# A change to a kernel

A Trainium2 kernel in raw Bass. Each change is traced through the code before it is run; then its result is given, and at the end why.

## The inputs

From the reference program:

~~~python
kernel_name = 'mk_cond_resid_d4_seqx_r4_a94a6c'
~~~

The reference program's inputs, by name, type and shape:

~~~text
x: float32 [4, 512, 256]
cond_8: float32 [4, 8]
L0_cond_skill_gate: float32 [8, 256, 1024]
L0_cond_skill_up: float32 [8, 256, 1024]
L0_cond_skill_down: float32 [8, 1024, 256]
L0_cond_shared_gate: float32 [256, 1024]
L0_cond_shared_up: float32 [256, 1024]
L0_cond_shared_down: float32 [1024, 256]
L1_cond_W_up: float32 [8, 512, 256]
L1_cond_b_up: float32 [8, 512]
L1_cond_W_gate: float32 [8, 512, 256]
L1_cond_b_gate: float32 [8, 512]
L1_cond_W_down: float32 [8, 256, 512]
L1_cond_b_down: float32 [8, 256]
L2_cond_weight: float32 [8, 256, 256]
L2_cond_mask: float32 [256, 256]
L2_cond_bias: float32 [256]
L3_cond_W_base: float32 [256, 256]
L3_cond_b_base: float32 [256]
L3_cond_As: float32 [8, 16, 256]
L3_cond_Bs: float32 [8, 256, 16]
~~~

## The kernel

This version passes the check below. Parts that the changes do not touch are left out, as marked.

~~~python
import numpy as np
import concourse.bass as bass
from concourse import mybir
from contextlib import ExitStack
F32 = mybir.dt.float32
F32R = mybir.dt.float32r
I32 = mybir.dt.int32
U32 = mybir.dt.uint32
ALU = mybir.AluOpType
ACT = mybir.ActivationFunctionType
AX = mybir.AxisListType
P = 128
B, S, D = 4, 512, 256
E = 8
# ... lines 15 to 17 left out
KD = D // P
NQ = S // P
MLP_CHUNKS = I0 // P
C1 = H1 // P
RAW_SLOTS = 3
W_SLOTS = 4
# ... lines 24 to 32 stand in the diff
OWN = (SHARED + 2 * MLP_CHUNKS, SHARED + 2 * MLP_CHUNKS, 2 * MLP_CHUNKS, 2 * MLP_CHUNKS)
FIRST_JOINT = {0: SHARED, 2: 0}
UNITS = {b: MLP_CHUNKS - c for b, c in FIRST_JOINT.items()}
# ... lines 36 to 38 left out
PRODUCTS, COPIES, SUMS, PARTS = 7, 3, 4, 3
SPLIT_AHEAD = 2
WARM = 6
FILL = 2
# ... lines 43 to 101 left out
def splits_done(b, i):
    return OWN_BEFORE[b] + i + 1
# ... lines 104 to 115 stand in the diff
    return order.index(what) + 1 - (b == 0)
def skill_of(b, i):
# ... lines 118 to 126 left out
def raw_slot(j):
    return (j - 1) % RAW_SLOTS
# ... lines 129 to 136 left out
    earlier = [(b2, i2) for b2, i2 in IN_ORDER[:IN_ORDER.index((b, i))] if SLOTS[b2][i2] == SLOTS[b][i]]
    return earlier[-1] if earlier else None
X_LAST = 4 * JOINT + KD
def build(nc, t):
    ctx = ExitStack()
    with ctx:
        def sb(name, shape, dt=F32):
            return ctx.enter_context(nc.sbuf_tensor(name, shape, dt))
        def sem(name):
            return ctx.enter_context(nc.semaphore(name))
        raw = sb("raw", [P, RAW_SLOTS, KIND, 2 * P])
# ... lines 148 to 152 left out
        x_nat = early[:, :].rearrange("p (b q d) -> p b q d", b=B, q=NQ)
        w2_raw = early[:, :].rearrange("p (g k d) -> p g (k d)", g=E, k=KD)
        x_hi = sb("x_hi", [P, KD, B * S], F32R)
# ... lines 156 to 167 left out
        a2 = sb("a2", [P, KD * D])
# ... lines 169 to 186 left out
        sums = sb("sums", [P, SUMS, P])
# ... lines 188 to 209 left out
        ident = sb("ident", [P, P])
        ones = sb("ones", [B, P])
        logits = sb("logits", [B, E])
        top_l = sb("top_l", [B, 8])
        arg_l = sb("arg_l", [B, 8], U32)
# ... lines 215 to 219 left out
        top_p = sb("top_p", [B, 8])
        arg_p = sb("arg_p", [B, 8], U32)
        pick = sb("pick", [B, PICK])
        wsum = sb("wsum", [B, 1])
        wrec = sb("wrec", [B, 1])
        wnorm = sb("wnorm", [B, 2])
# ... lines 226 to 234 stand in the diff
        bias1 = sb("bias1", [P, 2 * C1 + KD])
# ... lines 236 to 241 stand in the diff
        bank_b = [ctx.enter_context(nc.psum_tensor(f"bank_b{n}", [P, S], F32)) for n in range(2)]
        out0 = ctx.enter_context(nc.psum_tensor("out0", [P, KD, S], F32))
        tail = ctx.enter_context(nc.psum_tensor("tail", [P, KD, S], F32))
        raw_in = [sem(f"raw_in{s}") for s in range(RAW_SLOTS)]
        second_in = sem("second_in")
        skill_in = [sem(f"skill_in{c}") for c in range(2)]
        first_down_in = [sem(f"first_down_in{c}") for c in range(2)]
        x0_in = [sem(f"x0_in{k}") for k in range(KD)]
# ... lines 250 to 268 left out
        last_stored = sem("last_stored")
        const_pool = sem("const_pool")
# ... lines 271 to 277 stand in the diff
        a_ready = sem("a_ready")
        b_ready = sem("b_ready")
# ... lines 280 to 287 left out
        tail_ready = sem("tail_ready")
        tail_free = sem("tail_free")
# ... lines 290 to 292 left out
        x_hi_ready = sem("x_hi_ready")
# ... lines 294 to 306 left out
        x0_turned = sem("x0_turned")
# ... lines 308 to 311 left out
        first_in = [sem(f"first_in{k}") for k in range(KD)]
# ... lines 313 to 363 left out
        def down_blocks(b, m):
            place = 8 + 2 * ((m + (0 if b else 1)) % 3)
            return slice(place, place + 2)
        def combined(b, x, n):
            start = (n // 2 + (0 if b else JOINT)) * S
            return x[:, n % 2, start:start + S]
        def wait(eng, semaphore, value):
            if not (isinstance(value, int) and value <= 0):
# ... lines 372 to 377 stand in the diff
            return hi[:, n], lo[:, n]
        def own_raw(b, i):
            j = piece_of("own", b, i)
            return raw[:, raw_slot(j), :, (i % 2) * P:(i % 2 + 1) * P]
# ... lines 382 to 386 left out
        def _(sp):
            def load_piece(j, gate, up, down):
                slot, (kind, b, c) = raw_slot(j), PIECE_ORDER[j]
                if j >= RAW_SLOTS:
                    kind2, b2, c2 = PIECE_ORDER[j - RAW_SLOTS]
                    if kind2 == "own":
                        sp.wait_ge(split_lo, splits_done(b2, c2 + 1))
                    else:
                        sp.wait_ge(pair_w_lo, PARTS * (PAIRED[b2] + c2 + 1 - FIRST_JOINT[b2]) + 2)
                m = c if kind == "joint" or (b < JOINT and c < SHARED) else (c - (SHARED if b < JOINT else 0)) % MLP_CHUNKS
                cols = slice(m * P, (m + 2) * P)
                if j == 1:
                    return load_by_chunk(slot, m, gate, up, down)
                for n, w in ((0, gate), (2, up)):
                    sp.dma_start(raw[:, slot, n:n + 2, :],
                                 w.rearrange("(k p) i -> p k i", p=P)[:, :, cols]).then_inc(raw_in[slot], 16)
# ... lines 403 to 406 left out
            def load_by_chunk(slot, m, gate, up, down):
                for c in range(2):
                    place, rows = slice(c * P, (c + 1) * P), slice((m + c) * P, (m + c + 1) * P)
                    for n, w in ((0, gate), (2, up)):
                        sp.dma_start(raw[:, slot, n:n + 2, place],
                                     w.rearrange("(k p) i -> p k i", p=P)[:, :, rows]).then_inc(skill_in[c], 16)
                    sp.dma_start(raw[:, slot, 4:6, place], down[rows, :].rearrange("p (j d) -> p j d", j=KD)).then_inc(skill_in[c], 16)
# ... lines 414 to 420 stand in the diff
                for q in range(4):
                    sp.dma_start(raw1[32 * q:32 * (q + 1)].rearrange("j k (n i) -> j k n i", i=32), w[q])\
                        .then_inc(w1_in, 16)
            l1_weights = ((raw_gate1, "W_gate"), (raw_down1, "W_down"), (raw_up1, "W_up"))
            x_rows = t["x"].rearrange("b (q p) d -> b p q d", q=NQ)
            def load_x(b):
                blocks = t["x"][b].rearrange("(n j) (k q i) -> q j k n i", j=32, q=4, i=32)
                for q in range(4):
                    sp.dma_start(x_landed[b][32 * q:32 * (q + 1)].rearrange("j (k n i) -> j k n i", k=KD, i=32),
                                 blocks[q]).then_inc(x_in[b], 16)
            def first_rows(k):
                rows = slice(k * P, (k + 1) * P)
                for n, w in ((0, shared[0]), (2, shared[1])):
                    sp.dma_start(raw[:, raw_slot(0), n + k, 0:P], w[rows, 0:P]).then_inc(first_in[k], 16)
# ... lines 435 to 460 stand in the diff
                own_skill = c - (SHARED if b < JOINT else 0)
                if kind == "own" and own_skill >= 0 and own_skill % MLP_CHUNKS == 0:
                    rows = skill_rows(b, own_skill // MLP_CHUNKS)
                load_piece(j, *(rows if kind == "own" and own_skill >= 0 else shared))
                if (kind, b, c) == ("own", 0, 4):
# ... lines 466 to 471 left out
                if (kind, b, c) == ("own", 1, 6):
                    sp.wait_ge(turn_f, 3 * C1)
# ... lines 474 to 477 left out
            def store_tiles(b, place, tiles, rows_ready):
                sp.wait_ge(out_ready, rows_ready)
                sp.dma_start(t["out"][b].rearrange("(q p) d -> p q d", q=NQ)[:, tiles], place[:, tiles]).then_inc(last_stored, 16)
            store_tiles(JOINT, out_sb, slice(0, 2), 2 * JOINT + 1)
            store_tiles(JOINT, out_sb, slice(2, NQ), 2 * JOINT + 3)
            for q in (0, 2):
                store_tiles(B - 1, out_last, slice(q, q + 1), 2 * JOINT + 4 + q)
            sp.wait_ge(last_stored, 96)
        @block.gpsimd
        def _(pool):
            nc.gpsimd.memset(ident[:, :], 0.0).then_inc(const_pool, 1)
# ... lines 489 to 494 stand in the diff
            for q in range(4):
                rows = slice(32 * q, 32 * (q + 1))
# ... lines 497 to 509 left out
            pool.dma_start(bias2_rows, row("L2_cond_bias").broadcast_to([P, D])).then_inc(l3_in, 16)
            pool.dma_start(bias2[:, :], t["L2_cond_bias"].rearrange("(k p) -> p k", p=P),
# ... lines 512 to 525 stand in the diff
                                   .rearrange("a (c p) -> p (a c)", p=P), allow_slow_non_contiguous=True)\
                        .then_inc(bias1_in, 16)
# ... lines 528 to 534 stand in the diff
            for k in range(KD):
                pool.dma_start(b3_nat[:, k], t["L3_cond_Bs"][:, k * P:(k + 1) * P, :].rearrange("e p r -> p e r"))\
                    .then_inc(bias_nat_in, 16)
            pool.dma_start(bias2_again, row("L2_cond_bias").broadcast_to([P, D])).then_inc(bias_nat_in, 16)
# ... lines 539 to 541 left out
            pool.dma_start(bias_all[:, 3, 0:P], u3_dram.broadcast_to([P, P])).then_inc(u3_in, 16)
# ... lines 543 to 547 left out
            pool.dma_start(bias_all[:, :, :].rearrange("p b d -> p (b d)"),
                           bias_dram.rearrange("(a b) d -> a (b d)", a=1).broadcast_to([P, B * D])).then_inc(bias_rows_in, 16)
# ... lines 550 to 556 left out
        def _(act):
            def split(b, i):
# ... lines 559 to 561 left out
                else:
                    act.wait_ge(raw_in[raw_slot(j)], raw_landed(j))
# ... lines 564 to 578 left out
                nc.scalar.activation(split_slots(b, i)[0], own_raw(b, i), ACT.Copy).then_inc(split_hi, 1)
# ... lines 580 to 589 left out
            def hidden_hi(b, n):
# ... lines 591 to 595 left out
                nc.scalar.activation(hid_hi[:, tile_of(g)], hid[:, tile_of(g)], ACT.Copy).then_inc(hid_hi_ready, 1)
            def l3_operand_hi():
                act.wait_ge(l3_in, 48)
                nc.scalar.activation(a3_hi[:, :], a3, ACT.Copy).then_inc(l3_hi, 1)
                act.wait_ge(l3_f, 1)
                for b in range(B):
                    nc.scalar.activation(b3_y_hi[:, b * D:(b + 1) * D], b3_t[:, :], ACT.Copy, scale=y_lora[:, b:b + 1]).then_inc(l3_hi, 1)
            def later_x_hi(b):
# ... lines 604 to 606 left out
                nc.scalar.activation(x_hi[:, :, b * S:(b + 1) * S], x_turned[b].rearrange("p (k s) -> p k s", k=KD), ACT.Copy)\
                    .then_inc(x_hi_ready, 1)
            def turn_chunk_hi(b, c):
                act.wait_ge(turn_f, 3 * (C1 * b + c + 1))
                nc.scalar.activation(w1_chunk(b, c)[0], turned_w, ACT.Copy).then_inc(turn_hi, 1)
# ... lines 612 to 733 left out
            def first_head():
                for i in range(UNIT_AT[0]):
# ... lines 736 to 742 left out
                    if 0 <= i - X0_COPY_AT < KD:
                        k = i - X0_COPY_AT
                        nc.scalar.activation(out_pair[:, k], tail[:, k, :], ACT.Copy).then_inc(x0_copied, 1)
# ... lines 746 to 808 left out
            def pair_rest():
                b = JOINT + 1
                for i in range(OWN[b]):
# ... lines 812 to 823 left out
                    if i == A_REST_SPLIT:
                        weights_split_hi(a2_hi, a2[:, :], (a2_step, A_STEPS * (b + 1)))
                    if i in REST_LO_AT:
                        turn_chunk_hi(b, REST_LO_AT[i])
                    if i == CA_LAST + 1:
                        weights_split_hi(ca_last_hi, spare_of(b)[:, 1, :], (tail_ready, tails_before(b) + product_of(b, "ca")))
# ... lines 830 to 847 stand in the diff
            second()
            pair_head()
# ... lines 850 to 854 left out
        def _(dve):
# ... lines 856 to 859 left out
            def hidden(b, n, weight=None, bias=None):
# ... lines 861 to 864 left out
                if bias is not None:
                    ins = nc.vector.scalar_tensor_tensor(tile, bank, bias, tile, ALU.add, ALU.mult)
                elif weight is not None:
                    ins = nc.vector.scalar_tensor_tensor(tile, bank, weight, tile, ALU.mult, ALU.mult)
                else:
                    ins = nc.vector.tensor_tensor(tile, bank, tile, ALU.mult)
                ins.then_inc(hid_ready, 1)
# ... lines 872 to 900 left out
            def beside_first_l1(c):
# ... lines 902 to 905 left out
                elif c == 2:
                    later_x_lo(2)
                    weights_split_lo(0, 2, a2_hi, a2_lo, a2[:, :])
                elif c == 3:
                    x_turn_blocks(3)
            def stage_bias1(b):
# ... lines 912 to 926 stand in the diff
                else:
                    for k in range(KD):
                        block_k = a2[:, k * D + k * P:k * D + (k + 1) * P]
                        ins = nc.vector.tensor_tensor(block_k, block_k, ident[:, :], ALU.add)
                        if k == 0:
                            ins.then_inc(a2_step, 1)
                ins.then_inc(a2_step, 1)
            def c3_sum(b):
                dve.wait_ge(tail_ready, tails_before(b) + product_of(b, "c"))
# ... lines 936 to 945 left out
            def x_sum(b):
                for k in range(KD):
                    cols = batch_cols(b)
                    nc.vector.tensor_tensor((xs if b <= JOINT else xs_last)[:, k], x_lo[:, k, cols].bitcast(F32),
                                            x_hi[:, k, cols].bitcast(F32), ALU.add).then_inc(xsum_ready, 1)
            def x1(b):
# ... lines 952 to 955 left out
                for k in range(KD):
                    nc.vector.tensor_tensor(xs[:, k], sums_of(b - 1)[:, k, :], xs[:, k], ALU.add).then_inc(xs_ready, 1)
                residual_lo(b, 0)
            def x2(b, n_last):
                dve.wait_ge(down_done, hiddens_before(b) + n_last + 1)
                for k in range(KD):
                    nc.vector.scalar_tensor_tensor(xs[:, k], spare_of(b)[:, k, :], bias1[:, 2 * C1 + k:2 * C1 + k + 1],
                                                   xs[:, k], ALU.add, ALU.add).then_inc(xs_ready, 1)
            def output_rows(b, place, sums):
                tiles = place.shape[1]
                row = bias_all[:, b - 1:b].broadcast_to([P, tiles, D])
                nc.vector.tensor_tensor(place, sums.rearrange("p (q d) -> p q d", q=tiles), row, ALU.add).then_inc(out_ready, 1)
            def output(b):
                dve.wait_ge(bias_rows_in, 16)
                dve.wait_ge(tail_ready, tails_before(b) + product_of(b, "out"))
# ... lines 971 to 973 left out
            def closing():
                b = B - 1
                rows_done = tails_before(b) + product_of(b, "out")
                for m in range(2 * C1):
# ... lines 978 to 982 left out
                    if m == 0:
                        dve.wait_ge(xsum_ready, KD * B)
                        for k, done in enumerate(((bank0_done, 1), (down_done, hiddens_before(B)))):
                            dve.wait_ge(*done)
                            nc.vector.tensor_tensor(xs_last[:, k], tail[:, k, :], xs_last[:, k], ALU.add).then_inc(xs_ready, 1)
                    if m == 1:
                        closing_lo(0, xs_last_lo, xs_last, xs_last_hi)
                    if m == C1:
                        dve.wait_ge(down_done, hiddens_before(B) + C1)
                        for k in range(KD):
                            nc.vector.scalar_tensor_tensor(xs[:, k], out0[:, k, :], bias1[:, 2 * C1 + k:2 * C1 + k + 1],
                                                           xs[:, k], ALU.add, ALU.add).then_inc(xs_ready, 1)
                    if m == C1 + 1:
                        closing_lo(KD, xs_lo, xs, xs_hi)
                    if m == 2 * C1 - 2:
                        dve.wait_ge(turn_lo, C1 * B)
                        dve.wait_ge(rows_moved, 16 * b)
                        dve.wait_ge(tail_ready, rows_done)
                        output_rows(b, out_sb[:, 0:2], out0[:, 0, :])
                dve.wait_ge(tail_ready, rows_done + 1)
                output_rows(b, out_sb[:, 2:3], out0[:, 1, 0:D])
                for n in range(2 * KD):
                    k, h = n // 2, n % 2
                    dve.wait_ge(end_down, k + 1)
                    nc.vector.scalar_tensor_tensor(half(xs_last, k, h), half(tail, k, h), bias1_last[:, 2 * C1 + k:2 * C1 + k + 1],
                                                   half(xs_last, k, h), ALU.add, ALU.add).then_inc(end_f, 1)
                for h in range(2):
# ... lines 1010 to 1013 left out
                    if h == 0:
                        dve.wait_ge(tail_ready, rows_done + 2)
# ... lines 1016 to 1023 left out
            def half(tensor, k, h):
                return tensor[:, k, h * HALF:(h + 1) * HALF]
            steps = [0]
            def chain(ins):
# ... lines 1028 to 1048 stand in the diff
            def l3_turn_blocks():
                dve.wait_ge(turn_in, 192)
                nc.vector.transpose(base_t[:, :, :].rearrange("p k d -> p (k d)"), base_raw).then_inc(l3_turn, 1)
                nc.vector.transpose(b3_t[:, :], b3_raw).then_inc(l3_turn, 1)
            def l3_parts():
                dve.wait_ge(y_in, 16 * E)
                nc.vector.tensor_scalar(y_lora[:, :], y_rows[:, :], LORA_SCALE, None, ALU.mult).then_inc(l3_f, 1)
# ... lines 1056 to 1060 left out
                nc.vector.tensor_tensor_reduce(out=u3_work, in0=a3, in1=bias2_rows, scale=1.0, scalar=0.0,
                                               op0=ALU.mult, op1=ALU.add, accum_out=u3[:, :]).then_inc(u3_done, 1)
            def bias_base():
# ... lines 1064 to 1071 left out
                chain(nc.vector.tensor_tensor(base_b[:, :], base_b[:, :], bias2[:, :], ALU.add))
                chain(nc.vector.tensor_tensor(base_b[:, :], base_b[:, :], base_sum[:, :], ALU.add))
            def bias_lora():
                dve.wait_ge(u3_in, 16)
# ... lines 1076 to 1082 stand in the diff
                                               base_b[:, :].unsqueeze(2).broadcast_to([P, KD, B]), ALU.mult, ALU.add)\
                    .then_inc(bias_cols_ready, 1)
            def l3_operand_lo():
# ... lines 1086 to 1088 left out
                for b in range(B):
                    cols = slice(b * D, (b + 1) * D)
                    dve.wait_ge(l3_hi, b + 2)
                    nc.vector.scalar_tensor_tensor(b3_y_lo[:, cols], b3_t[:, :], y_lora[:, b:b + 1], b3_y_hi[:, cols].bitcast(F32),
                                                   ALU.mult, ALU.subtract).then_inc(l3_lo, 1)
            route_steps = [0]
            def step(ins):
                route_steps[0] += 1
                ins.then_inc(route_step, 1)
                dve.wait_ge(route_step, route_steps[0])
            def route_maximum():
# ... lines 1100 to 1102 left out
                step(nc.vector.tensor_scalar(neg_max[:, :], top_l[:, 0:1], -1.0, None, ALU.mult))
            def route_top2():
                dve.wait_ge(exp_done, 1)
                step(nc.vector.reciprocal(zrec[:, :], zsum[:, :]))
                step(nc.vector.tensor_scalar(prob[:, :], expo[:, :], zrec[:, 0:1], None, ALU.mult))
# ... lines 1108 to 1125 stand in the diff
                    if i == SHARED:
                        dve.wait_ge(mine_staged, 1)
                    hidden(0, i, weight=mine[:, skill_of(0, i):skill_of(0, i) + 1] if i >= SHARED else None)
# ... lines 1129 to 1282 left out
            def pair_unit(b, m):
# ... lines 1284 to 1323 left out
                nc.vector.scalar_tensor_tensor(low_sum, low_sum, -1.0, first_copy[b], ALU.mult, ALU.mult).then_inc(pair_hid, 1)
# ... lines 1325 to 1399 left out
            nc.vector.memset(ones[:, :], 1.0).then_inc(const_dve, 1)
# ... lines 1401 to 1406 left out
                    .then_inc(split_lo, 1)
            def first_parts(k):
# ... lines 1409 to 1426 stand in the diff
            first_x_parts(1)
            dve.wait_ge(second_hi, 1)
# ... lines 1429 to 1435 stand in the diff
            second()
            pair_head()
            for m in range(UNITS[JOINT]):
# ... lines 1439 to 1442 left out
        def _(pe):
# ... lines 1444 to 1451 left out
            def gate_or_up(b, pair, half, weights, v_hi, v_lo):
                (hi, lo), n = weights, 2 * half
                bank = (bank_a, bank_b)[half][tile_of(hiddens_before(b) + pair)]
                for k in range(KD):
                    ins = product(bank[:, :], hi[:, n + k], lo[:, n + k], v_hi(k), v_lo(k), k == 0, k == KD - 1)
                ins.then_inc((a_ready, b_ready)[half], 1)
            def down(b, n, weights, banks, start, stop):
# ... lines 1459 to 1465 left out
                for j in range(KD):
                    ins = nc.tensor.matmul(banks[:, j, :], hi[:, 4 + j], hid_lo[:, tile], start=False, stop=stop)
                ins.then_inc(down_done, 1)
# ... lines 1469 to 1471 left out
            def first_gate_up():
                (hi, lo), cols = split_slots(0, 0), slice(0, S)
# ... lines 1474 to 1482 stand in the diff
                    pe.wait_ge(tail_free if k else first_x_lo, 1)
                    for (bank, n), done in zip(banks, (a_ready, b_ready)):
                        ins = nc.tensor.matmul(bank, hi[:, n + k], x_lo[:, k, cols], start=False, stop=k == KD - 1)
                        if k == KD - 1:
                            ins.then_inc(done, 1)
            def l0_gate_up(b, i):
# ... lines 1489 to 1494 left out
                gate_up(b, hidden_of(b, i), split_slots(b, i),
                        lambda k: x_hi[:, k, batch_cols(b)], lambda k: x_lo[:, k, batch_cols(b)])
# ... lines 1497 to 1503 stand in the diff
            def last_down(b):
                down(b, -1, split_slots(b - 1, OWN[b - 1] - 1), tail, False, True)
# ... lines 1506 to 1517 left out
            def l1_down(b, c, n):
                if c == 0 and b >= JOINT:
                    pe.wait_ge(weights_f, b + 1)
# ... lines 1521 to 1527 stand in the diff
                else:
                    pe.wait_ge(xs_ready, 4 * (b - 1) + 2)
                for k in range(KD):
                    rows, cols = slice(k * P, (k + 1) * P), bass.ds(b * D, D)
                    ins = product(spare_of(b)[:, 0, k * D:(k + 1) * D], a3_hi[:, rows], a3_lo[:, rows],
                                  b3_y_hi[:, cols], b3_y_lo[:, cols], True, True)
                ins.then_inc(tail_ready, 1)
            def ca_product(b):
# ... lines 1536 to 1543 left out
                for j in range(KD):
                    for k in range(KD):
                        rows = slice(k * D + j * P, k * D + (j + 1) * P)
                        cols = slice(k * D, (k + 1) * D)
                        ins = product(place[:, 1, j * D:(j + 1) * D], a2_hi[:, rows], a2_lo[:, rows],
                                      c3_hi[:, cols], c3_lo[:, cols], k == 0, k == KD - 1)
                ins.then_inc(tail_ready, 1)
            def x4_tiles(tiles, bank_of):
                for q in tiles:
                    rows = slice(q * P, (q + 1) * P)
                    for k in range(KD):
                        cols = slice(k * D, (k + 1) * D)
                        ins = product(bank_of(q), xs_hi[:, k, rows], xs_lo[:, k, rows], ca_hi[:, cols], ca_lo[:, cols],
                                      k == 0, k == KD - 1)
                return ins
            def x4(b):
                pe.wait_ge(xs_lo_ready, 4 * (b - 1) + 4)
                pe.wait_ge(weights_lo, 3 * b)
                x4_tiles(range(NQ), lambda q: spare_of(b)[:, q // 2, (q % 2) * D:(q % 2 + 1) * D]).then_inc(tail_ready, 1)
            def closing():
# ... lines 1564 to 1578 left out
                for m in range(1, 2 * C1):
                    gate_up_of(m)
                    down_of(m - 1)
                    if m == 2 * C1 - 2:
                        pe.wait_ge(xs_lo_ready, X_LAST + 2 * KD)
                        x4_tiles((0, 1), lambda q: out0[:, 0, q * D:(q + 1) * D]).then_inc(tail_ready, 1)
                x4_tiles((2,), lambda q: out0[:, 1, 0:D]).then_inc(tail_ready, 1)
# ... lines 1586 to 1588 left out
                for j in range(KD):
# ... lines 1590 to 1592 left out
                    nc.tensor.matmul(tail[:, j, :], hi[:, 4 + j], hid_lo[:, tile], start=False, stop=True).then_inc(end_down, 1)
                pe.wait_ge(out_ready, 2 * JOINT + 1)
                x4_tiles((3,), lambda q: out0[:, 0, 0:D]).then_inc(tail_ready, 1)
                banks = (bank_a[0], bank_b[0], bank_a[1], bank_b[1])
                rows = lambda q: slice(q * P, (q + 1) * P)
                def high_rows(k, h):
                    cols = slice(k * D, (k + 1) * D)
# ... lines 1600 to 1603 left out
                def low_rows(h):
                    pe.wait_ge(end_lo, KD * (h + 1))
                    for q in (2 * h, 2 * h + 1):
                        for k in range(KD):
                            ins = nc.tensor.matmul(banks[q][:, 0:D], xs_last_lo[:, k, rows(q)], ca_last_hi[:, k * D:(k + 1) * D],
                                                   start=False, stop=k == KD - 1)
                        ins.then_inc(end_rows, 1)
                high_rows(0, 0)
                high_rows(0, 1)
                high_rows(1, 0)
# ... lines 1614 to 1633 stand in the diff
                    if i == C_PLACE[0]:
                        c_product(0)
# ... lines 1636 to 1661 left out
            def pair_product_of(b0, m, k):
                start = 16 * (m % 2)
                cols = lambda x, b, j: x[:, j, b * S:(b + 1) * S]
# ... lines 1665 to 1673 left out
            def pair_down_of(b, m, n):
# ... lines 1675 to 1679 left out
                for j in range(KD):
                    ins = product((out0, tail)[n][:, j, :], w_hi_blocks[:, blocks.start + j], w_lo_blocks[:, blocks.start + j],
                                  hi, lo, m == 0 and n == 1, m + 1 == UNITS[b] and n == 0)
                ins.then_inc(pair_down, 1)
# ... lines 1684 to 1780 left out
            def fill(times):
                for _ in range(times):
                    nc.tensor.matmul(out0[:, 0, 0:P], filler, filler, start=True, stop=True)
            pe.wait_ge(warm_ready, 1)
            warm_up(WARM)
# ... lines 1786 to 1793 stand in the diff
            second()
            pair_head()
# ... lines 1796 to 1818 left out
~~~

## The check

Each version is built for the chip and then run in the instruction-level simulator with its race detector on. The run must end, and the outputs must be finite and agree with the reference within bounds. A version can fail by a data race, a semaphore race, a deadlock, NaN or inf, wrong values, a read of memory that it has not written, or a refusal by the build. The simulator fills memory that was never written with NaN and refuses most reads of bytes that still belong to an earlier tile.

## Change 1, to the kernel above

~~~diff
--- before.py
+++ after.py
@@ -24,9 +24,8 @@
 KIND = 2 * 3
 SCALE = 1.0 / 12
 LORA_SCALE = 32.0 / R
-PICK = 5 + E
+PICK = 2 + E
 HALF = S // 2
-PREPS = ["x", "route"]
 PAIRED = {0: 0, 2: 6}
 JOINT = 2
 SHARED = 2
@@ -104,12 +103,12 @@
 def highs_done(b, i):
     return splits_done(b, i) - 2
 def tails_before(b):
-    return b * 3 - 1 + len(PREPS) if b else len(PREPS)
+    return b * 3 - 1 if b else 0
 def hidden_of(b, i):
     return i + (0 if b == 0 or i <= L1_PLACE[b] else C1)
 def downs_done(b, i):
     return hiddens_before(b) + hidden_of(b, i) + 1
-ROUTE_STEPS = 13
+ROUTE_STEPS = 9
 A_STEPS = E + 3
 def product_of(b, what):
     order = ("c", "ca", "out") if b == 3 else ("c", "out", "ca") if b == 2 else ("out", "c", "ca")
@@ -226,9 +225,7 @@
         wpart = sb("wpart", [B, 2])
         warm = hid[:, 0, 0:P]
         filler = xs_hi[:, 0, 0:P]
-        pick_diag = sb("pick_diag", [B, B, PICK])
         picks = sb("picks", [P, B, PICK])
-        chosen = sb("chosen", [1, B * 3], I32)
         y_rows = sb("y_rows", [P, B])
         y_lora = sb("y_lora", [P, B])
         bias1_raw = sb("bias1_raw", [P, 2 * C1 + KD])
@@ -236,6 +233,7 @@
         bias1_last = sb("bias1_last", [P, 2 * C1 + KD])
         spare = sb("spare", [P, 3])
         mine = sb("mine", [P, PICK])
+        picks_dram = nc.dram_tensor("pick_rows", (B, PICK), F32, kind="Internal").ap()
         u3_dram = nc.dram_tensor("u3_row", (1, P), F32, kind="Internal").ap()
         bias_dram = nc.dram_tensor("bias_rows", (B, D), F32, kind="Internal").ap()
         bank_a = [ctx.enter_context(nc.psum_tensor(f"bank_a{n}", [P, S], F32)) for n in range(2)]
@@ -271,7 +269,9 @@
         const_dve = sem("const_dve")
         route_step = sem("route_step")
         exp_done = sem("exp_done")
-        chosen_ready = sem("chosen_ready")
+        share_step = sem("share_step")
+        picks_out = sem("picks_out")
+        picks_in = sem("picks_in")
         prep_step = sem("prep_step")
         split_hi = sem("split_hi")
         split_lo = sem("split_lo")
@@ -372,6 +372,10 @@
                 eng.wait_ge(semaphore, value)
         def batch_cols(b):
             return bass.ds(b * S, S)
+        def skill_index(b, n):
+            return arg_p[b:b + 1, n:n + 1].bitcast(I32)
+        def opcode_index(b):
+            return arg_l[b:b + 1, 0:1].bitcast(I32)
         weight_slots = [(res_hi, res_lo, 0), (res_hi, res_lo, 1), (w_hi, w_lo, 2), (w_hi, w_lo, 3), (w_hi, w_lo, 0), (w_hi, w_lo, 1)]
         def split_slots(b, i):
             hi, lo, n = weight_slots[SLOTS[b][i]]
@@ -414,7 +418,7 @@
             shared = [t["L0_cond_shared_" + n] for n in ("gate", "up", "down")]
             skill = [t["L0_cond_skill_" + n] for n in ("gate", "up", "down")]
             def skill_rows(b, n):
-                e = sp.value_load(chosen[0:1, 3 * b + n:3 * b + n + 1], min_val=0, max_val=E - 1)
+                e = sp.value_load(skill_index(b, n), min_val=0, max_val=E - 1)
                 return [w[bass.ds(e, 1)].rearrange("a r c -> (a r) c") for w in skill]
             def load_l1(e, raw1, name):
                 w = t["L1_cond_" + name][bass.ds(e, 1)].rearrange("a (n j) (k q i) -> q j (a k) n i", j=32, q=4, i=32)
@@ -435,26 +439,22 @@
             for k in range(KD):
                 cols = slice(k * P, (k + 1) * P)
                 sp.dma_start(x_nat[:, 0, :, cols], x_rows[0][:, :, cols]).then_inc(x0_in[k], 16)
-                if k:
-                    first_rows(k)
-            for n, w in ((0, shared[0]), (2, shared[1])):
-                sp.dma_start(raw[:, raw_slot(0), n:n + 2, P:2 * P],
-                             w.rearrange("(k p) i -> p k i", p=P)[:, :, P:2 * P]).then_inc(second_in, 16)
+                first_rows(k)
             for c in range(2):
                 cols = slice(c * P, (c + 1) * P)
                 sp.dma_start(raw[:, raw_slot(0), 4:6, cols], shared[2][cols, :].rearrange("p (j d) -> p j d", j=KD))\
                   .then_inc(first_down_in[c], 16)
             def first_l1(n):
                 sp.wait_ge(*((l3_turn, 2), (l3_lo, 1))[n % 2])
-                load_l1(sp.value_load(chosen[0:1, 2:3], min_val=0, max_val=E - 1), *l1_weights[n])
+                load_l1(sp.value_load(opcode_index(0), min_val=0, max_val=E - 1), *l1_weights[n])
             def later_l1(b):
                 sp.wait_ge(turn_f, 3 * C1 * b)
-                e = sp.value_load(chosen[0:1, 3 * b + 2:3 * b + 3], min_val=0, max_val=E - 1)
+                e = sp.value_load(opcode_index(b), min_val=0, max_val=E - 1)
                 for turned_x, (raw1, name) in enumerate(l1_weights[1:] + l1_weights[:1], start=1):
                     if b == 1 and turned_x > 1:
                         sp.wait_ge(x_turn, turned_x)
                     load_l1(e, raw1, name)
-            sp.wait_ge(chosen_ready, 1)
+            sp.wait_ge(route_step, 7)
             for j, (kind, b, c) in enumerate(PIECE_ORDER):
                 if j == 0:
                     continue
@@ -489,6 +489,21 @@
             pool.wait_ge(const_pool, 1)
             nc.gpsimd.affine_select(out=ident[:, :], in_=ident[:, :], compare_op=ALU.not_equal, fill=1.0, base=0,
                                     pattern=[[-1, P]], channel_multiplier=1).then_inc(const_pool, 1)
+            share_steps = [0]
+            def share(ins):
+                share_steps[0] += 1
+                ins.then_inc(share_step, 1)
+                pool.wait_ge(share_step, share_steps[0])
+            pool.wait_ge(route_step, ROUTE_STEPS)
+            share(nc.gpsimd.tensor_copy(pick[:, 2:PICK], logits[:, :]))
+            share(nc.gpsimd.tensor_scalar(wnorm[:, :], top_p[:, 0:2], wrec[:, 0:1], None, ALU.mult))
+            share(nc.gpsimd.tensor_scalar(wpart[:, :], wnorm[:, :], SCALE, None, ALU.mult))
+            share(nc.gpsimd.tensor_scalar(wnorm[:, :], wnorm[:, :], 1.0 - SCALE, None, ALU.mult))
+            share(nc.gpsimd.tensor_tensor(pick[:, 0:2], wnorm[:, :], wpart[:, :], ALU.add))
+            pool.dma_start(picks_dram, pick[:, :]).then_inc(picks_out, 16)
+            pool.wait_ge(picks_out, 16)
+            pool.dma_start(picks[:, :, :].rearrange("p b n -> p (b n)"),
+                           picks_dram.rearrange("(a b) n -> a (b n)", a=1).broadcast_to([P, B * PICK])).then_inc(picks_in, 16)
             pool.wait_ge(split_lo, splits_done(0, 3))
             base_blocks = t["L3_cond_W_base"].rearrange("(n j) (k q i) -> q j k n i", j=32, q=4, i=32)
             b3_blocks = t["L3_cond_Bs"].rearrange("(q e) (n j) r -> q e j n r", q=4, j=32)
@@ -512,14 +527,14 @@
                            allow_slow_non_contiguous=True).then_inc(l3_in, 16)
             pool.dma_start(mask_nat[:, :].rearrange("p (k d) -> p k d", k=KD),
                            t["L2_cond_mask"].rearrange("(k p) d -> p k d", p=P)).then_inc(w2_in, 16)
-            pool.wait_ge(tail_ready, PREPS.index("x") + 1)
+            pool.wait_ge(x0_turned, 2 * KD)
             pool.wait_ge(x_turn, 1)
             pool.wait_ge(split_lo, splits_done(0, W2_AT))
             for k in range(KD):
                 pool.dma_start(w2_raw[:, :, k * D:(k + 1) * D],
                                t["L2_cond_weight"][:, k * P:(k + 1) * P, :].rearrange("g p d -> p g d")).then_inc(w2_in, 16)
             def load_biases(b):
-                e = pool.value_load(chosen[0:1, bass.ds(b * 3 + 2, 1)], min_val=0, max_val=E - 1)
+                e = pool.value_load(opcode_index(b), min_val=0, max_val=E - 1)
                 for n, name in enumerate(("b_up", "b_gate", "b_down")):
                     width = KD if n == 2 else C1
                     pool.dma_start(bias1_raw[:, n * C1:n * C1 + width], t["L1_cond_" + name][bass.ds(e, 1)]
@@ -528,7 +543,6 @@
             def store(b):
                 pool.wait_ge(out_ready, 2 * (b + 1))
                 pool.dma_start(t["out"][b].rearrange("(q p) d -> p q d", q=NQ), out_sb[:, :, :]).then_inc(rows_moved, 16)
-            pool.wait_ge(chosen_ready, 1)
             load_biases(0)
             pool.wait_ge(split_lo, splits_done(0, BIAS_LOADS_AT))
             pool.dma_start(base_nat, t["L3_cond_W_base"].rearrange("(k p) d -> p k d", p=P)).then_inc(bias_nat_in, 16)
@@ -830,18 +844,20 @@
             act.dma_start(logits[:, :], t["cond_8"]).then_inc(cond_in, 16)
             act.wait_ge(const_dve, 1)
             nc.scalar.activation(spare[0:B, 1:2], ones[:, 0:1], ACT.Exp)
-            for n, name in ((0, "gate"), (2, "up")):
-                act.dma_start(raw[:, raw_slot(0), n, 0:P], t["L0_cond_shared_" + name][0:P, 0:P]).then_inc(first_in[0], 16)
             act.wait_ge(route_step, 3)
             nc.scalar.activation(expo[:, :], logits[:, :], ACT.Exp, bias=neg_max[:, :],
                                  accum_out=zsum[:, :]).then_inc(exp_done, 1)
-            act.wait_ge(x0_turned, 1)
-            nc.scalar.activation(x_hi[:, 0, 0:S], tail[:, 0, :], ACT.Copy).then_inc(x_hi_ready, 1)
-            act.wait_ge(tail_ready, 1)
-            nc.scalar.activation(x_hi[:, 1, 0:S], tail[:, 1, :], ACT.Copy).then_inc(x_hi_ready, 1)
+            nc.scalar.activation(spare[0:B, 2:3], ones[:, 0:1], ACT.Gelu_apprx_tanh)
+            for n, name in ((0, "gate"), (2, "up")):
+                act.dma_start(raw[:, raw_slot(0), n:n + 2, P:2 * P], t["L0_cond_shared_" + name]
+                              .rearrange("(k p) i -> p k i", p=P)[:, :, P:2 * P]).then_inc(second_in, 16)
+            for k in range(KD):
+                for h in range(2):
+                    act.wait_ge(x0_turned, 2 * k + h + 1)
+                    cols = slice(h * HALF, (h + 1) * HALF)
+                    nc.scalar.activation(x_hi[:, k, cols], tail[:, k, cols], ACT.Copy).then_inc(x_hi_ready, 1)
             act.wait_ge(second_in, 32)
             nc.scalar.activation(res_hi[:, 1, 0:4], raw[:, raw_slot(0), 0:4, P:2 * P], ACT.Copy).then_inc(second_hi, 1)
-            nc.scalar.activation(spare[0:B, 2:3], ones[:, 0:1], ACT.Gelu_apprx_tanh)
             first_head()
             for m in range(UNITS[0]):
                 pair_unit(0, m)
@@ -912,15 +928,16 @@
                 dve.wait_ge(bias1_in, 48 * b)
                 nc.vector.tensor_copy((bias1 if b < B else bias1_last)[:, :], bias1_raw[:, :]).then_inc(bias1_staged, 1)
             def stage_mine(b):
+                dve.wait_ge(picks_in, 16)
                 nc.vector.tensor_copy(mine[:, :], picks[:, b, :]).then_inc(mine_staged, 1)
             def a2_step_n(b, n):
                 wait(dve, a2_step, b * A_STEPS + n)
                 if n == 0:
                     dve.wait_ge(w2_in, 48)
-                    dve.wait_ge(tail_free, len(PREPS))
-                    ins = nc.vector.tensor_scalar(a2[:, :], w2_raw[:, 0, :], picks[:, b, 5:6], None, ALU.mult)
+                    dve.wait_ge(picks_in, 16)
+                    ins = nc.vector.tensor_scalar(a2[:, :], w2_raw[:, 0, :], picks[:, b, 2:3], None, ALU.mult)
                 elif n < E:
-                    ins = nc.vector.scalar_tensor_tensor(a2[:, :], w2_raw[:, n, :], picks[:, b, 5 + n:6 + n], a2[:, :],
+                    ins = nc.vector.scalar_tensor_tensor(a2[:, :], w2_raw[:, n, :], picks[:, b, 2 + n:3 + n], a2[:, :],
                                                          ALU.mult, ALU.add)
                 elif n == E:
                     ins = nc.vector.tensor_tensor(a2[:, :], a2[:, :], mask_nat[:, :], ALU.mult)
@@ -1028,21 +1045,12 @@
                 steps[0] += 1
                 ins.then_inc(prep_step, 1)
                 dve.wait_ge(prep_step, steps[0])
-            def take_chosen():
-                dve.wait_ge(tail_ready, PREPS.index("route") + 1)
-                sums = out0[:, 1, 0:B * PICK]
-                nc.vector.tensor_copy(chosen[0:1, :].rearrange("p (b n) -> p b n", n=3),
-                                      sums[0:1, :].rearrange("p (b n) -> p b n", n=PICK)[:, :, 2:5])\
-                    .then_inc(chosen_ready, 1)
-            def take_picks():
-                dve.wait_ge(tail_ready, PREPS.index("route") + 1)
-                nc.vector.tensor_copy(picks[:, :, :].rearrange("p b n -> p (b n)"), out0[:, 1, 0:B * PICK]).then_inc(tail_free, 1)
             def x_turn_blocks(b):
                 dve.wait_ge(x_in[b], 64)
                 nc.vector.transpose(x_turned[b], x_landed[b]).then_inc(x_turn, 1)
             def later_x_lo(b):
                 dve.wait_ge(x_turn, b)
-                dve.wait_ge(x_hi_ready, KD + b)
+                dve.wait_ge(x_hi_ready, 2 * KD + b)
                 cols = slice(b * S, (b + 1) * S)
                 nc.vector.tensor_tensor(x_lo[:, :, cols], x_turned[b].rearrange("p (k s) -> p k s", k=KD),
                                         x_hi[:, :, cols].bitcast(F32), ALU.subtract).then_inc(x_lo_ready, 1)
@@ -1076,7 +1084,7 @@
                 chain(nc.vector.tensor_tensor(b3_u3, b3_nat, u3_row.unsqueeze(1).broadcast_to([P, KD, E, R]), ALU.mult))
                 chain(nc.vector.tensor_reduce(b3_sum, b3_u3, op=ALU.add, axis=AX.X))
             def bias_columns():
-                y = picks[:, :, 5:PICK].unsqueeze(1).broadcast_to([P, KD, B, E])
+                y = picks[:, :, 2:PICK].unsqueeze(1).broadcast_to([P, KD, B, E])
                 chain(nc.vector.tensor_tensor(b3_shares, b3_sum.unsqueeze(2).broadcast_to([P, KD, B, E]), y, ALU.mult))
                 chain(nc.vector.tensor_reduce(bias_cols[:, :, :], b3_shares, op=ALU.add, axis=AX.X))
                 nc.vector.scalar_tensor_tensor(bias_cols[:, :, :], bias_cols[:, :, :], LORA_SCALE,
@@ -1108,18 +1116,8 @@
                 step(nc.vector.max(top_p[:, :], prob[:, :]))
                 step(nc.vector.max_index(arg_p[:, :], top_p[:, :], prob[:, :]))
                 step(nc.vector.tensor_tensor(wsum[:, :], top_p[:, 0:1], top_p[:, 1:2], ALU.add))
-            def route_shares():
+            def route_norm():
                 step(nc.vector.reciprocal(wrec[:, :], wsum[:, :]))
-                step(nc.vector.tensor_scalar(wnorm[:, :], top_p[:, 0:2], wrec[:, 0:1], None, ALU.mult))
-                step(nc.vector.tensor_scalar(wpart[:, :], wnorm[:, :], SCALE, None, ALU.mult))
-                nc.vector.tensor_copy(pick[:, 2:4], arg_p[:, 0:2])
-                nc.vector.tensor_copy(pick[:, 4:5], arg_l[:, 0:1])
-                nc.vector.tensor_copy(pick[:, 5:PICK], logits[:, :])
-                step(nc.vector.scalar_tensor_tensor(pick[:, 0:2], wnorm[:, :], 1.0 - SCALE, wpart[:, :],
-                                                    ALU.mult, ALU.add))
-                dve.wait_ge(const_pool, 2)
-                step(nc.vector.tensor_tensor(pick_diag[:, :, :], pick[:, :].unsqueeze(1).broadcast_to([B, B, PICK]),
-                                             ident[0:B, 0:B].unsqueeze(2).broadcast_to([B, B, PICK]), ALU.mult))
                 assert route_steps[0] == ROUTE_STEPS, route_steps
             def first_head():
                 for i in range(UNIT_AT[0]):
@@ -1409,18 +1407,16 @@
                 part = raw[:, raw_slot(0), k:4:2, 0:P]
                 dve.wait_ge(first_in[k], 32)
                 nc.vector.tensor_copy(res_hi[:, 0, k:4:2], part).then_inc(first_hi, 1)
-                if k == 0:
-                    take_chosen()
                 dve.wait_ge(first_hi, k + 1)
                 nc.vector.tensor_tensor(res_lo[:, 0, k:4:2], part, res_hi[:, 0, k:4:2].bitcast(F32), ALU.subtract)\
                     .then_inc(first_lo, 1)
             def first_x_parts(k):
-                dve.wait_ge(x_hi_ready, k + 1)
+                dve.wait_ge(x_hi_ready, 2 * (k + 1))
                 nc.vector.tensor_tensor(x_lo[:, k, 0:S], tail[:, k, :], x_hi[:, k, 0:S].bitcast(F32), ALU.subtract)\
                     .then_inc(tail_free if k else first_x_lo, 1)
             route_maximum()
             route_top2()
-            route_shares()
+            route_norm()
             first_parts(0)
             first_x_parts(0)
             first_parts(1)
@@ -1429,7 +1425,6 @@
             nc.vector.tensor_tensor(res_lo[:, 1, 0:4], raw[:, raw_slot(0), 0:4, P:2 * P], res_hi[:, 1, 0:4].bitcast(F32), ALU.subtract)\
                 .then_inc(second_lo, 1)
             first_down_parts(0)
-            take_picks()
             first_head()
             for m in range(UNITS[0]):
                 pair_unit(0, m)
@@ -1474,9 +1469,11 @@
                 banks = ((bank_a[0][:, :], 0), (bank_b[0][:, :], 2))
                 for k in range(KD):
                     pe.wait_ge(first_hi, k + 1)
-                    pe.wait_ge(x_hi_ready, k + 1)
+                    pe.wait_ge(x_hi_ready, 2 * (k + 1))
                     for bank, n in banks:
                         nc.tensor.matmul(bank, hi[:, n + k], x_hi[:, k, cols], start=k == 0, stop=False)
+                    if k == 0:
+                        turn_first_x(1)
                     pe.wait_ge(first_lo, k + 1)
                     for bank, n in banks:
                         nc.tensor.matmul(bank, lo[:, n + k], x_hi[:, k, cols], start=False, stop=False)
@@ -1497,7 +1494,6 @@
             def l0_down(b, i):
                 if (b, i) == (0, 0):
                     pe.wait_ge(split_lo, 1)
-                    pe.wait_ge(tail_free, PREPS.index("route") + 1)
                 if (b, i) == (JOINT, 0):
                     pe.wait_ge(weights_lo, 3 * b)
                 down(b, hidden_of(b, i), split_slots(b, i), sums_of(b), i == 0 and b in PAIRED, False)
@@ -1521,7 +1517,7 @@
                 down(b, n, (w1_hi[:, c], w1_lo[:, c]), spare_of(b), c == 0, c == C1 - 1)
             def c_product(b):
                 if b == 0:
-                    pe.wait_ge(tail_free, len(PREPS))
+                    pe.wait_ge(tail_free, 1)
                     pe.wait_ge(l3_lo, 1 + B)
                 elif b < JOINT:
                     pe.wait_ge(out_ready, 2 * b)
@@ -1614,20 +1610,12 @@
                 low_rows(0)
                 high_rows(1, 1)
                 low_rows(1)
-            def turn_first_x():
-                for k in range(KD):
-                    pe.wait_ge(x0_in[k], 16)
-                    for q in range(NQ):
-                        ins = nc.tensor.transpose(tail[:, k, q * P:(q + 1) * P], x_nat[:, 0, q, k * P:(k + 1) * P],
-                                                  ident[:, :])
-                    if k == 0:
+            def turn_first_x(k):
+                pe.wait_ge(x0_in[k], 16)
+                for q in range(NQ):
+                    ins = nc.tensor.transpose(tail[:, k, q * P:(q + 1) * P], x_nat[:, 0, q, k * P:(k + 1) * P], ident[:, :])
+                    if q % 2:
                         ins.then_inc(x0_turned, 1)
-                        fill(FILL)
-                ins.then_inc(tail_ready, 1)
-            def route():
-                pe.wait_ge(route_step, ROUTE_STEPS)
-                nc.tensor.matmul(out0[:, 1, 0:B * PICK], ones[:, :], pick_diag[:, :, :].rearrange("p b n -> p (b n)"),
-                                 start=True, stop=True).then_inc(tail_ready, 1)
             def first_head():
                 for i in range(UNIT_AT[0]):
                     l0_gate_up(0, i)
@@ -1786,8 +1774,8 @@
             pe.wait_ge(warm_ready, 2)
             pe.wait_ge(const_pool, 2)
             pe.wait_ge(const_dve, 1)
-            turn_first_x()
-            route()
+            turn_first_x(0)
+            fill(FILL)
             first_head()
             for m in range(UNITS[0]):
                 pair_unit(0, m)
~~~

### Trace

1. Hunks in order.
- `PICK = 2 + E` (10), `PREPS` gone.
- `tails_before` drops the two preparatory counts; `ROUTE_STEPS = 9`.
- `pick_diag` and `chosen` go; `picks_dram` arrives.
- Semaphores: `chosen_ready` out; `share_step`, `picks_out`, `picks_in` in.
- `skill_index` and `opcode_index` read `arg_p` and `arg_l` in place.
- SP: indices from those; the `second_in` loads leave; `first_rows(k)` runs for both k; the gate is `route_step` 7.
- Pool: five `share` steps, a DRAM round trip to `picks`; the `w2_raw` gate becomes `x0_turned` 4; `load_biases` uses `arg_l`.
- ACT: `second_in` loads arrive, Gelu warm-up moves earlier, `x_hi` is made in four halves.
- DVE: `picks_in` waits, picks columns from 2, `x_hi_ready` counts doubled, `take_chosen` and `take_picks` removed, `route_norm`.
- PE: `turn_first_x(k)` is split and increments twice per k; `route` is removed; `tail_free` waits change.

2. Route count. ACT's Exp waits `route_step` 3, after the step writing `neg_max`. `route_top2` adds reciprocal (4), prob (5), max (6), max_index (7), wsum (8). `route_norm` adds wrec (9), which agrees with the constant. SP waits 7, exactly when `arg_p` is complete; `arg_l` feeds an earlier step. Pool waits 9 before any index load. The removed `chosen_ready` waits are covered.

3. Pool arithmetic. Does any step read unfinished data? `share` increments and waits after every instruction, so `wnorm`, `wpart`, the scaled `wnorm` and the sum are ordered, and 11/12·w + 1/12·w matches the old expression. All operands are SBUF, which GpSimd may access. `pick[:, 2:PICK]` takes eight logits, and the other two columns are written before the DMA. No column of `pick` is unwritten.

4. DRAM round trip. `pool.wait_ge(picks_out, 16)` follows the store and precedes the load. The Trainium skill's DMA page requires the full completion count before a dependent DMA, and 16 is the full count here. The broadcast is 4·10 = 40 elements per partition, equal to `B * PICK`. `stage_mine` and `a2_step_n` step 0 wait `picks_in` 16. `bias_columns` has no wait of its own, but it runs on DVE in program order; its place is in left-out lines, though `bias_base` needs loads issued much later on Pool. No failure follows from printed lines.

5. Removed `dve.wait_ge(const_pool, 2)`. DVE still reads `ident` in the last A steps. PE waits `const_pool` 2 before `turn_first_x(0)`; ACT waits `x0_turned`; `first_x_parts(0)` waits `x_hi_ready` 2. The chain orders DVE after the `affine_select`, so this closes.

6. Tail counts. Old `tails_before(0)` was 2, from `turn_first_x` and `route`. Both `tail_ready` increments are gone and the new value is 0; for b=1 the old 4 becomes 2. `tail_free` formerly reached 2, now 1 from `first_x_parts(1)`; `c_product(0)` waits 1. `out0` no longer holds route sums, so removing the wait in `l0_down` leaves nothing unread; `fill` writes `out0` on PE itself.

7. Loads. `first_in[k]`: two SP DMAs give 32 for each k. `second_in`: two ACT DMAs give 32, and ACT waits 32. The destinations `n:n + 2`, columns P to 2P match the old ones. `w2_raw` overlays `x_nat`; `x0_turned` 4 means all eight transposes have read it. These close.

8. Deadlock. PE does `turn_first_x(0)`, `fill`, then waits `first_hi` 1 and `x_hi_ready` 2. ACT reaches 2 from `x0_turned` 1 and 2, already supplied. PE issues the high products, then `turn_first_x(1)`, raising `x0_turned` to 3 and 4. ACT raises `x_hi_ready` to 3 and 4; `first_x_parts(1)` waits 4 and raises `tail_free`. DVE's `first_parts(0)` and `first_x_parts(0)` need only the first pair. No cycle exists. `later_x_lo(b)` waits 4+b, matching four early increments.

9. The split transposes. `tail` is `[P, KD, S]` fp32: 512·4 = 2048 bytes per k, so `tail[:, k, :]` is exactly one PSUM bank over 128 partitions. For k=0, q=0 and q=1 write columns 0 to 255; `if q % 2:` raises `x0_turned` to 1 at q=1. PE then goes straight to q=2 and q=3, writing columns 256 to 511 of that bank. No wait stands between q=1 and q=2.

10. The reader. For k=0, h=0 ACT runs `act.wait_ge(x0_turned, 1)` and reads `tail[:, 0, 0:256]`. Is that ordered against q=2 and q=3? The condition is met by q=1 alone, and PE waits for nothing from ACT before q=2. The bytes are disjoint, but bank and all four quadrants are shared. The PSUM page of the Trainium skill says that a TensorE write with a ScalarE read in one bank and quadrant collides even at disjoint columns, and that guarding must be by bank and quadrant, not by address.

11. Could ACT happen to be late or early? If ACT were held by Exp or DMA issue until q=3 finished, k=0 might escape; `x0_in[0]` must also land first. For k=1, ACT has finished k=0 (PE waited `x_hi_ready` 2), so it is waiting at `x0_turned` 3 when PE starts `turn_first_x(1)`. The q=1 increment releases it directly while PE has two more 128-column transposes for the same bank. The overlap is therefore likely there. The earlier kernel signalled once per bank: ACT waited for `x0_turned` 1 after all four transposes of k=0, and `tail_ready` 1 after those of k=1.

12. Other sharing of the bank. `first_x_parts(0)` reads `tail[:, 0]` after `x_hi_ready` 2, when ACT is finished with its two `x_hi` copies of it and PE writes only `tail[:, 1]`. `first_x_parts(1)` waits 4. Those are clean, so the fault is confined to the first-half reads.

13. Weighing. Routing, the DRAM trip, counts and queue order hold on the printed lines. One fault stands: ACT's first-half copy of each `tail` bank is unordered against PE's third and fourth transposes into that bank. Nothing else competes for first place. The remaining doubt is whether the race check works by bank or only by bytes. The forecast is a PSUM bank conflict between PE and ACT on `tail`, most surely at k=1.

Verdict before the run: it fails with a data race (chance of passing: 27 in 100).

### Result

The version failed with a data race.

~~~text
PsumBankConflict: PSUM bank conflict (core 0): Activation READ(tail) and the earlier PE WRITE(tail) both use PSUM bank 6, partitions 0-31, and nothing orders them: the earlier instruction is PE instruction #10 and engine Activation is only synchronized with PE instructions through #8.
Prior Instruction I-3822 :  PE Matmult out=[dt.float32@tail_set+384:[[1024, 128], [1, 128]]] in=[dt.float32@ident_set:[[128, 128], [1, 128]], dt.float32@early_set+768:[[4096, 128], [1, 128]]] start_tensor_calc=True stop_tensor_calc=True is_transpose=True tile_size=(128, 128) tile_position=(0, 0)  update:S[x0_turned]++1
Current Instruction I-1082 : ACT Activation wait:S[x0_turned]>=1 out=[dt.float32r@x_hi_set:[[4096, 128], [1, 256]]] in=[dt.float32@tail_set:[[1024, 128], [1, 256]], 0, 1, 0] func=ActivationFunctionType.Copy  update:S[x_hi_ready]++1
~~~

## Trying a fix

Step 10 found this fault. In the message, `tail_set+384` is the k=0, q=3 transpose, PE #10. ACT's 256-column read waits `x0_turned>=1`, which covers PE only through #8, q=1. Both use bank 6. Each half must wait for count `2 * (k + 1)`; k=1 has the same slip.

~~~diff
--- before.py
+++ after.py
@@ -854,5 +854,5 @@
             for k in range(KD):
                 for h in range(2):
-                    act.wait_ge(x0_turned, 2 * k + h + 1)
+                    act.wait_ge(x0_turned, 2 * (k + 1))
                     cols = slice(h * HALF, (h + 1) * HALF)
                     nc.scalar.activation(x_hi[:, k, cols], tail[:, k, cols], ACT.Copy).then_inc(x_hi_ready, 1)
~~~

PE raises `x0_turned` to 2 at q=3 of k=0 and to 4 at q=3 of k=1, so both ACT halves now start after all writes to their bank. PE waits for ACT only after supplying the count, so no cycle forms, and Pool's count of 4 and all `x_hi_ready` counts stay. The risk left is a second fault in the routing, Pool or `tail_free` changes, hidden by this early stop; the printed counts speak against it. Chance of passing: 82 in 100.

The patched version passed the check.

The pass confirms that nothing else printed or hidden behind this fault stops the check; the patched version was not run on a chip. The patch cures the fault and adds no more order than the bank needs. h=1 already waited for `2 * k + 2`, so only h=0 changes. It gives up the overlap of ACT's first-half copy with q=2 and q=3. One increment per k after the q loop, with its waits recounted, would also do.

## Why change 1 failed

The rule comes from the PSUM page of the Trainium skill: guard by bank × quadrant, not by address. The kernel before the change kept it by signalling ACT once per bank, after the last transpose into it. A run on a chip would be harmed if the accesses overlap: the page measured `PSUM_COLLISION` and wrong read data for TensorE-write with ScalarE-read, disjoint columns included. This kernel on a chip: not run.

The trace in hindsight. Steps 9 and 10 decided it. Step 11 ranked k=1 as the surer overlap; the checker reported k=0, since it needs only a missing order.

The result settles the doubt in step 13: for this ACT read and PE write in PSUM, the check works by bank and partitions, not only by bytes. The patched version's pass supports steps 2 to 8 in the simulator as a whole, the Pool steps and the DRAM trip included. The patch changes no increment, so the `x0_turned` and `x_hi_ready` counts in steps 5, 7 and 8 were run too, except that ACT now starts its first half of each k at the second increment of that k. No run tested a single hunk alone. Step 4 left the place of `bias_columns` to left-out lines, and step 2's clause that `arg_l` feeds an earlier step is not borne out by the printed lines: after the change they read it only through `opcode_index`, and the line that writes it is left out.

To carry over. When a change signals a reader part-way through a series of TensorE writes so that it can start on finished columns, check that the remaining writes go to another PSUM bank or quadrant, or wait for that reader; disjoint columns of one bank do not suffice.
